# A change to a kernel

A Trainium2 kernel in raw Bass. Each change is traced through the code before it is run; then its result is given, and at the end why.

## The inputs

From the reference program:

~~~python
kernel_name = 'mk_gnn_preln_d1_gnn_r8_e717e5'
_drawn_inputs = setup_inputs
def setup_inputs(seed: int=0):
    np.random.seed(seed)
    _w = jnp.asarray
    def _rec_inputs():
        import jax
        import jax.numpy as jnp
        _gk = jax.random.key(seed)
        x = -0.0003713 + 1 * jax.random.normal(jax.random.fold_in(_gk, 1), (6250, 128), jnp.float32)
        _s = jax.random.randint(jax.random.fold_in(_gk, 2), (100000,), 0, 6250, jnp.int32)
        _d = jax.random.randint(jax.random.fold_in(_gk, 3), (100000,), 0, 6250, jnp.int32)
        _loop = jnp.arange(6250, dtype=jnp.int32)
        src = jnp.concatenate([_s, _d, _loop])
        dst = jnp.concatenate([_d, _s, _loop])
        _o = jnp.argsort(dst, stable=True)
        src = src[_o]
        dst = dst[_o]
        edge_attr_64 = 0.000155561 + 1.00019 * jax.random.normal(jax.random.fold_in(_gk, 11), (206250, 64), jnp.float32)
        return (x, src, dst, edge_attr_64)
    x, src, dst, edge_attr_64 = _rec_inputs()
    def _L0_gnn_setup():
        import jax, jax.numpy as jnp
        import numpy as np
        N, E, D, ED = (12500, 75000, 128, 64)
        RMS_EPS = 1.1920929e-07
        DEG_POWER = 0.5
        key = jax.random.key(seed)
        ks = jax.random.split(key, 12)
        s = 0.05
        return {'x': jax.random.normal(ks[0], (N, D), jnp.float32), 'edge_index': jax.random.randint(ks[1], (2, E), 0, N, jnp.int32), 'edge_attr': jax.random.normal(ks[2], (E, ED), jnp.float32), 'W1n': jax.random.normal(ks[3], (D, D), jnp.float32) * s, 'b1n': jnp.zeros((D,), jnp.float32), 'W2n': jax.random.normal(ks[4], (D, D), jnp.float32) * s, 'b2n': jnp.zeros((D,), jnp.float32), 'W1e': jax.random.normal(ks[5], (ED, D), jnp.float32) * s, 'b1e': jnp.zeros((D,), jnp.float32), 'W2e': jax.random.normal(ks[6], (D, D), jnp.float32) * s, 'b2e': jnp.zeros((D,), jnp.float32), 'gin_eps': jnp.float32(0.0), 'rms_w': jnp.ones((D,), jnp.float32)}
    _L0_gnn_all = _L0_gnn_setup()
    _L0_gnn_in = {k: v for k, v in _L0_gnn_all.items() if k in ('W1n', 'b1n', 'W2n', 'b2n', 'W1e', 'b1e', 'W2e', 'b2e', 'gin_eps', 'rms_w')}
    del _L0_gnn_all
    return {'x': x, 'src': src, 'dst': dst, 'edge_attr_64': edge_attr_64, 'L0_gnn_W1n': _L0_gnn_in['W1n'], 'L0_gnn_b1n': _L0_gnn_in['b1n'], 'L0_gnn_W2n': _L0_gnn_in['W2n'], 'L0_gnn_b2n': _L0_gnn_in['b2n'], 'L0_gnn_W1e': _L0_gnn_in['W1e'], 'L0_gnn_b1e': _L0_gnn_in['b1e'], 'L0_gnn_W2e': _L0_gnn_in['W2e'], 'L0_gnn_b2e': _L0_gnn_in['b2e'], 'L0_gnn_gin_eps': _L0_gnn_in['gin_eps'], 'L0_gnn_rms_w': _L0_gnn_in['rms_w']}
def setup_inputs(seed=0):
    import zlib
    import numpy as np
    out = dict(_drawn_inputs(seed))
    spreads = {'L0_gnn_b1n': (0.0, 1.396),
     'L0_gnn_b2n': (0.0, 0.606),
     'L0_gnn_b1e': (0.0, 2.0),
     'L0_gnn_b2e': (0.0, 2.0),
     'L0_gnn_rms_w': (1.0, 0.2)}
    factors = {'edge_attr_64': 8.0, 'L0_gnn_W1e': 8.0, 'L0_gnn_W2e': 3.995}
    for name, (base, spread) in spreads.items():
        noise = np.random.default_rng([zlib.crc32(name.encode()), seed]).standard_normal(out[name].shape)
        drawn = base * np.exp(spread * noise) if base else spread * noise
        out[name] = jnp.asarray(drawn.astype(out[name].dtype))
    for name, factor in factors.items():
        out[name] = (out[name] * factor).astype(out[name].dtype)
    return out
~~~

## The kernel

This version passes the check below. Parts that the changes do not touch are left out, as marked.

~~~python
import concourse.bass as bass
from concourse import mybir
from contextlib import ExitStack
F32 = mybir.dt.float32
F16 = mybir.dt.float16
BF16 = mybir.dt.bfloat16
I32 = mybir.dt.int32
U8 = mybir.dt.uint8
ALU = mybir.AluOpType
ACT = mybir.ActivationFunctionType
AX = mybir.AxisListType
N, E, D, ED = 6250, 206250, 128, 64
NB = 128
NBLK = -(-N // NB)
NP = 128 * NBLK
OUT_PARTS = [(0, 112), (112, N // NBLK)]
PREST = N - N // NBLK * NBLK
WIN = 128
# ... lines 19 to 25 left out
RL = 3
GROUP_AT = [0, 5, 10, 14]
S = -(-E // (128 * TS))
# ... lines 29 to 34 left out
GW = 32
CW = NBLK * W
XC = TD * W
# ... lines 38 to 40 left out
LB = 6
LK = 2 * NBLK
SCALE_S = 2.0 ** 15
ROW = 1 + D
XW = ROW + D
SLICE = 7
DVE_SLICES = 5
J = 2 * S
DIV, SHIFT = 2675, 17
assert all(n * DIV >> SHIFT == n // NBLK and n * DIV < 2 ** 24 for n in range(NB * NBLK))
ACCW = N + 2 * WIN
ROWP = -(-S * TD * 128 // 128)
MASKED = -4096.0
MID = (W - 1) / 2
MASKS = 6
EPS_LN = 1e-5
EPS_RMS = 1.1920929e-07
def build(nc, t):
    ctx = ExitStack()
    with ctx:
        def sb(name, shape, dt=F32):
            return ctx.enter_context(nc.sbuf_tensor(name, shape, dt))
# ... lines 63 to 68 stand in the diff
        rel_s = sb("rel_s", [128, S, TS])
        rel_d = sb("rel_d", [128, S, TD])
        lo_h = sb("lo_h", [128, S, TD], F16)
        iota_l = sb("iota_l", [128, 128, LB], F16)
        hi_f = sb("hi_f", [128, S, TD])
        code = sb("code", [128, S, TD])
        s_parts = sb("s_parts", [128, LK], F16)
        off = sb("off", [128, 3, S])
# ... lines 77 to 85 left out
        w1n = sb("w1n", [D, D])
        w2n = sb("w2n", [D, D])
        b1n = sb("b1n", [D, 1])
        b2e_col = sb("b2e_col", [D, 1])
        b2e_b = sb("b2e_b", [128, D])
        rmsw_b = sb("rmsw_b", [128, D])
        eps1 = sb("eps1", [128, 1])
        bias_split = sb("bias_split", [128, 2, 4 * D], BF16)
        ones_bf = sb("ones_bf", [128, 128], BF16)
        zeros_bf = sb("zeros_bf", [1, 128], BF16)
        ident = sb("ident", [128, 128])
# ... lines 97 to 103 left out
        ones = sb("ones", [128, 128])
        stat = sb("stat", [128, 6, NBLK])
# ... lines 106 to 114 left out
        bank2 = [ctx.enter_context(nc.psum_tensor(f"bank{2 * i}_{2 * i + 1}", [128, 1024], F32)) for i in range(4)]
        bank = [bank2[i // 2][:, i % 2 * 512:i % 2 * 512 + 512] for i in range(8)]
        T16 = t_words[:, :].bitcast(F16).rearrange("p (k f) -> p k f", k=NBLK)
        o = [0]
        def take(*dims):
            size = 1
            for d in dims:
                size *= d
            o[0] += size
            assert o[0] <= 29056, o[0]
            return arena[:, o[0] - size:o[0]]
        x_sb = take(NBLK, D).rearrange("p (k d) -> p k d", k=NBLK)
        rows = take(NBLK, ROW).rearrange("p (k d) -> p k d", k=NBLK)
        epilogue_from = o[0]
        work = take(NBLK * D)
        scaled_rows = work.rearrange("p (k d) -> p k d", k=NBLK)
# ... lines 131 to 136 stand in the diff
        q = [0]
        def temp(width):
            q[0] += width
            assert q[0] <= NBLK * D
            return t_words[:, q[0] - width:q[0]]
        dst_e, heads = temp(S * TS), temp(S * TS)
        src_d = hi_f[:, :, :].rearrange("p s t -> p (s t)")
        src_row, src_row16 = temp(ROWP), temp(-(-ROWP // 4)).bitcast(U8)[:, 0:ROWP]
# ... lines 145 to 150 left out
        def split_sems(names, scope):
            return [sem(n, scope) for n in names.split()]
        slices = [(k, min(k + SLICE, NBLK)) for k in range(0, NBLK, SLICE)]
        halves = [(0, 4 * SLICE), (4 * SLICE, NBLK)]
        def per_node(ap, p0=0, p1=128):
            return ap[p0 * NBLK:p1 * NBLK, :].rearrange("(p k) d -> p k d", k=NBLK)
# ... lines 157 to 173 left out
        loop.low_b = take(2 * TD * 128 // 4).bitcast(U8).rearrange("p (u e) -> p u e", u=2)
        loop.low_t = take(RL * 2 * 128 // 2).bitcast(F16).rearrange("p (r t e) -> p r t e", r=RL, t=2)
        loop.code_oh = take(2 * 2 * (CW + 1) // 2).bitcast(F16).rearrange("p (u t c) -> p u t c", u=2, t=2)
        loop.low_oh = take(2 * LB * 128 // 2).bitcast(F16).rearrange("p (u n t) -> p u n t", u=2, t=LB)
        loop.sel_d = take(TD, GW).rearrange("p (t w) -> p t w", t=TD)
        loop.sel_g = take(TG, GW).rearrange("p (t w) -> p t w", t=TG)
        loop.s_d = take(2, TD).rearrange("p (u t) -> p u t", u=2)
        loop.place = take(3, WIN).rearrange("p (a n) -> p a n", a=3)
        loop.sum_g = take(2 * D)
        loop.sum_d = take(D)
        loop.sum_x = take(D)
        loop.turned = take(2 * WIN)
        loop.picked = take(2 * LK)
# ... lines 187 to 196 stand in the diff
            def _(sp):
                sp.dma_start(dst_e.bitcast(I32), t["dst_e"]).then_inc(dst_in, 16)
                sp.dma_start(heads.bitcast(I32), t["heads"].broadcast_to((128, S * TS))).then_inc(heads_in, 16)
                sp.dma_start(head_off.bitcast(I32), t["head_off"]).then_inc(edge_in, 16)
                sp.dma_start(base_b.bitcast(I32), t["base"].broadcast_to((128, 2 * S))).then_inc(edge_in, 16)
                for to, of in [(parts_f[:, 0, 0, :], t["b1e"]), (parts_f[:, 0, 1, :], t["b2n"]),
                               (b2e_b[:, :], t["b2e"].broadcast_to((128, D)))]:
# ... lines 204 to 206 left out
                weights = [
                    (w1n[:, :], t["W1n"]), (w1e[0:ED, :], t["W1e"]), (w1e[ED:2 * ED, :], t["W1e"]), (w2e[:, :], t["W2e"]),
                    (w2n[:, :], t["W2n"]), (rmsw_b[:, :], t["rms_w"].broadcast_to((128, D))),
# ... lines 210 to 215 left out
                for half in range(2):
                    for b in range(2):
                        for m in range(3):
                            row = half * ED + m
                            sp.dma_start(bias_split[row:row + 1, b, :].rearrange("o (g d) -> o g d", d=D),
                                         parts[:, b, m, :].unsqueeze(1).broadcast_to((1, 4, D))).then_inc(split_in, 16)
                sp.wait_ge(low_src_ready, 1)
                sp.dma_start(low_src.rearrange("s e -> (s e)").rearrange("(p r) -> p r", p=128), src_row16).then_inc(low_src_out, 16)
                sp.wait_ge(s_written, 1)
                sp.wait_ge(based, len(slices))
# ... lines 226 to 231 stand in the diff
                sp.wait_ge(stored, 16)
            @block.scalar
            def _(act):
                for j, (k0, k1) in enumerate(slices):
                    act.dma_start(x_sb[:, k0:k1, :], per_node(t["x"])[:, k0:k1, :]).then_inc(x_in[j], 16)
                act.wait_ge(consts, 4)
                nc.scalar.activation(iota_rep, iota[:, :].unsqueeze(2).broadcast_to((128, 128, J)), ACT.Copy).then_inc(repeated, 1)
                for j, (k0, k1) in enumerate(slices):
                    if k0 >= halves[1][0]:
                        act.wait_ge(x_in[j], 16)
                        for k in range(k0, k1):
                            ins = nc.scalar.activation(rows[:, k, 1:ROW], x_sb[:, k, :], ACT.Copy, accum_out=stat[:, 0, k:k + 1])
                ins.then_inc(summed_x, 1)
                act.wait_ge(mean_ready, 1)
                for k in range(*halves[1]):
                    ins = nc.scalar.activation(rows[:, k, 1:ROW], x_sb[:, k, :], ACT.Square, bias=stat[:, 1, k:k + 1],
                                               accum_out=stat[:, 2, k:k + 1])
                ins.then_inc(summed_sq, 1)
                def root(out, of, k):
                    act.wait_ge(squared, k)
                    nc.scalar.activation(out, of, ACT.Sqrt).then_inc(root_ready, 1)
                root(stat[:, 3, :], stat[:, 2, :], 1)
                act.wait_ge(scale_ready, 1)
                for j, (k0, k1) in enumerate(slices):
                    for k in range(k0, k1):
                        ins = nc.scalar.activation(rows[:, k, 1:ROW], x_sb[:, k, :], ACT.Relu, bias=stat[:, 4, k:k + 1],
# ... lines 258 to 263 stand in the diff
                    nc.scalar.activation(scaled_rows[:, k, :], rows[:, k, 1:ROW], ACT.Copy, scale=stat[:, 0, k:k + 1]).then_inc(scaled_late, 1)
                for j, (k0, k1) in enumerate(slices):
                    if j < DVE_SLICES:
                        act.wait_ge(scaled, j + 1)
                    else:
                        act.wait_ge(scaled_late, k1 - slices[DVE_SLICES][0])
                    nc.scalar.activation(T16[:, k0:k1, 0:D], scaled_rows[:, k0:k1, :], ACT.Copy).then_inc(high_part, 1)
            @block.gpsimd
            def _(pool):
# ... lines 273 to 276 left out
                nc.gpsimd.memset(ones[:, :], 1.0).then_inc(consts, 1)
# ... lines 278 to 295 left out
                for j, (k0, k1) in enumerate(slices):
                    pool.wait_ge(normed, j + 1)
                    nc.gpsimd.tensor_tensor(rows[:, k0:k1, 1:ROW], rows[:, k0:k1, 1:ROW],
                                            b2e_b[:, :].unsqueeze(1).broadcast_to((128, k1 - k0, D)), ALU.add).then_inc(based, 1)
                pool.wait_ge(deg_done, 1)
                nc.gpsimd.memset(acc[:, :], 0.0)
            @block.tensor
            def _(pe):
                pe.wait_ge(consts, 4)
                pe.wait_ge(found, 1)
                for j in range(5):
                    mm = nc.tensor.matmul(bank[4][:, 0:1], ones_bf[:, :], outside[:, j:j + 1], start=j == 0, stop=j == 4)
                mm.then_inc(total_ready, 1)
                pe.wait_ge(w_in, 16 * 9)
                nc.tensor.matmul(bank[6][:, 0:1], w1n[:, :], b2e_col[:, :], start=True, stop=True).then_inc(b1n_ps, 1)
                def degree_pass(p):
                    pe.wait_ge(oh_ready, p + 1)
                    for j in range(J):
                        mm = nc.tensor.matmul(bank[5][0:XC, j:j + 1], tile_oh[:, j, :, :].rearrange("p w t -> p (w t)"), ones_bf[:, 0:1],
                                              start=True, stop=True)
                    mm.then_inc(counted, 1)
                    pe.wait_ge(spread_ready, p + 1)
                    for j in range(J):
                        mm = nc.tensor.matmul(bank[7][:, 0:NBLK], low_of[0:XC, :, j], high_of[0:XC, :, j], start=False, stop=j == J - 1,
                                              skip_group_check=True)
                    mm.then_inc(placed, 1)
                pe.wait_ge(zeros_ready, 1)
                nc.tensor.matmul(bank[7][:, 0:NBLK], zeros_bf[:, :], zeros_bf[:, 0:NBLK], start=True, stop=True).then_inc(placed, 1)
                pe.wait_ge(npass_ready, 1)
# ... lines 325 to 330 stand in the diff
                def step(ins):
                    n[0] += 1
                    ins.then_inc(dve, 1)
                    v.wait_ge(dve, n[0])
                nc.vector.memset(ones_bf[:, :], 1.0)
                nc.vector.memset(outside[:, :], 0.0)
                nc.vector.memset(zeros_bf[:, :], 0.0).then_inc(zeros_ready, 1)
                v.wait_ge(consts, 1)
                pos_i = stat[:, 5, 0:4].bitcast(I32)
                nc.vector.tensor_scalar(stat[:, 5, 4:5], part_f[:, :], 9363.0, None, ALU.mult)
                nc.vector.tensor_copy(pos_i[:, 2:3], part_f[:, :])
                step(nc.vector.tensor_scalar(stat[:, 5, 5:6], part_f[:, :], 3641.0, None, ALU.mult))
# ... lines 343 to 370 left out
                for j, (limit, op) in enumerate(((W / 2, ALU.is_gt), (0.0, ALU.is_lt), (0.0, ALU.is_lt),
                                                 (float(WIN - GW + 1), ALU.is_ge), (float(GW - W), ALU.is_gt))):
                    ins = nc.vector.tensor_scalar(outside[:, j:j + 1], extreme[:, j:j + 1], limit, None, op)
                ins.then_inc(found, 1)
# ... lines 375 to 392 left out
                def statistics(j):
                    v.wait_ge(x_in[j], 16)
                    for k in range(*slices[j]):
                        ins = nc.vector.bn_stats(bn[:, k, :], x_sb[:, k, :])
# ... lines 397 to 437 left out
                def degree_pass(p):
                    m = [0]
                    def pass_step(ins):
                        m[0] += 1
                        ins.then_inc(deg_step, 1)
                        v.wait_ge(deg_step, p * 6 + m[0])
                    rel_t = rel.rearrange("p (j t) -> p j t", t=TD)
                    for w in range(W):
                        ins = nc.vector.tensor_scalar(tile_oh[:, :, w, :], rel_t, float(w) - MID, None, ALU.is_equal)
                    ins.then_inc(oh_ready, 1)
# ... lines 448 to 454 left out
                    v.wait_ge(placed, p + 1)
# ... lines 456 to 460 left out
                    nc.vector.tensor_tensor(high_of[0:XC, :, :], high_of[0:XC, :, :],
                                            nid_h[0:XC, 2, :].unsqueeze(1).broadcast_to((XC, NBLK, J)), ALU.mult).then_inc(spread_ready, 1)
# ... lines 463 to 470 left out
                for (out, _), (a, h) in zip(by_group(rel_flat, heads), by_group(dst_e, heads)):
                    ins = nc.vector.tensor_tensor(out, a, h, ALU.subtract)
                ins.then_inc(rel_s_ready, 1)
# ... lines 474 to 491 left out
                nc.vector.tensor_copy(src_row16, row_i).then_inc(low_src_ready, 1)
                step(nc.vector.tensor_copy(flat[1], times_i))
                step(nc.vector.scalar_tensor_tensor(out=flat[2], in0=flat[1], scalar=-float(NBLK), in1=src_d, op0=ALU.mult, op1=ALU.add))
                v.wait_ge(placed, n_pass + 1)
                nc.vector.tensor_scalar(deg[:, :], bank[7][:, 0:NBLK], 1.0, None, ALU.max).then_inc(squared, 1)
                inverse_root(stat[:, 1, :], deg[:, :], stat[:, 0, :])
                nc.vector.tensor_copy(rows[:, :, 0], stat[:, 1, :]).then_inc(s_written, 1)
                nc.vector.tensor_scalar(stat[:, 2, :], stat[:, 1, :], SCALE_S, None, ALU.mult).then_inc(deg_done, 1)
                v.wait_ge(based, len(slices))
                step(nc.vector.tensor_scalar(stat[:, 0, :], stat[:, 1, :], x_scale[:, 0:1], None, ALU.mult))
                v.sem_inc(scale_s, 1)
                for j, (k0, k1) in enumerate(slices[:DVE_SLICES]):
                    nc.vector.tensor_tensor(scaled_rows[:, k0:k1, :], rows[:, k0:k1, 1:ROW],
                                            stat[:, 0, k0:k1].unsqueeze(2).broadcast_to((128, k1 - k0, D)),
                                            ALU.mult).then_inc(scaled, 1)
                step(nc.vector.tensor_copy(s_parts[:, 0:NBLK], stat[:, 2, :]))
                nc.vector.tensor_tensor(s_parts[:, NBLK:LK], stat[:, 2, :], s_parts[:, 0:NBLK], ALU.subtract)
                v.wait_ge(b1n_ps, 1)
                step(nc.vector.tensor_scalar(eps1[:, :], eps1[:, :], 1.0, None, ALU.add))
                step(nc.vector.tensor_scalar(stat[:, 5, 0:1], bank[6][:, 0:1], eps1[:, 0:1], None, ALU.mult))
                nc.vector.tensor_tensor(b1n[:, :], b1n[:, :], stat[:, 5, 0:1], ALU.subtract)
                for j, (k0, k1) in enumerate(slices):
                    v.wait_ge(high_part, j + 1)
                    nc.vector.tensor_tensor(T16[:, k0:k1, D:2 * D], scaled_rows[:, k0:k1, :], T16[:, k0:k1, 0:D], ALU.subtract)
                v.wait_ge(split_in, 16 * 12)
        n_pass = nc.values_load(npass_i[0:1, 1:2], min_val=1, max_val=NPASS)
        with nc.Fori(0, n_pass) as _:
# ... lines 519 to 675 stand in the diff
    nc.all_engine_barrier()
    for s in sems:
        nc.sync.sem_clear(s)
    nc.all_engine_barrier()
def fetched(c, i):
    first, n = UNITS_G[i]
    return [j for j in range(first, first + n) if (c * TS + TILE_G[j]) * 128 < E]
def landings(c, u, i):
    return sum(16 * len(fetched(b, i)) for b in range(u, c + 1, 2))
def live(c):
    return not isinstance(c, int) or 0 <= c < S
def steps(eng, one):
# ... lines 688 to 702 left out
def load_first(sp, t, loop, low_src, loaded):
    for c in range(2):
        sp.dma_start(loop.idx[:, c, :], t["src_g"][c, :, :]).then_inc(loaded, 16)
        sp.dma_start(loop.low_b[:, c, :], low_src[c:c + 1, :].broadcast_to((128, TD * 128))).then_inc(loaded, 16)
    sp.wait_ge(loaded, 64)
def edge_pass(nc, t, loop, table, low_src, T16, acc, rel_s, rel_d, lo_h, iota_l, hi_f, code, s_parts, off, base_f, base_i,
# ... lines 709 to 712 left out
    sum_g, sum_d, sum_x, turned = loop.sum_g, loop.sum_d, loop.sum_x, loop.turned
    with ExitStack() as st:
        def sem(name):
            return st.enter_context(nc.semaphore(name))
        every = []
        def known(name):
            every.append(sem(name))
            return every[-1]
        codes_ready = known("codes_ready")
        first_in = known("first_in")
# ... lines 723 to 754 left out
        with nc.Block() as block:
            @block.sync
            def _(sp):
                def one(c, u):
                    if not live(c):
                        return
                    def attributes(q):
                        if c >= 2:
                            sp.wait_ge(z_ps, (c - 2) * U + (q + 1) * (U // AP))
                        pairs = slice(q * (TS // 2 // AP), (q + 1) * (TS // 2 // AP))
                        sp.dma_start(attr[:, u, pairs, :], t["attr"][c, :, pairs, :]).then_inc(attr_in[u][q], 16)
                    if c < 2:
                        for q in range(AP):
                            attributes(q)
                        return
                    sp.wait_ge(low_t_ready, (c - 1) * UL)
                    sp.dma_start(low_b[:, u, :], low_src[c:c + 1, :].broadcast_to((128, TD * 128))).then_inc(low_in[u], 16)
                    attributes(0)
                    attributes(1)
                    for i in range(UG):
                        sp.wait_ge(gathered[u][i], landings(c - 2, u, i))
                    sp.dma_start(idx[:, u, :], t["src_g"][c, :, :]).then_inc(idx_in[u], 16)
                    attributes(2)
                steps(sp, one)
                sp.wait_ge(low_t_ready, S * UL)
                for c in (S - 2, S - 1):
                    for i in range(UG):
                        sp.wait_ge(gathered[c % 2][i], landings(c, c % 2, i))
                load_first(sp, t, loop, low_src, first_in)
            @block.gpsimd
            def _(pool):
                def one(c, u):
                    if not live(c):
                        return
                    if c >= 2:
                        pool.wait_ge(idx_in[u], (c - u) * 8)
                    for i in range(UG):
                        if not (isinstance(c, int) and c < 2):
                            pool.wait_ge(summed_g, (c - 2) * UG + (i + 1))
                            pool.sem_inc(slot_free, 1)
                        for j in fetched(c, i):
                            nc.gpsimd.indirect_dma_start(
                                out=edge_rows[:, u, j, 0:ROW], out_offset=None, in_=table,
                                in_offset=bass.IndirectOffsetOnAxis(ap=idx[:, u, j:j + 1], axis=0)).then_inc(gathered[u][i], 16)
                steps(pool, one)
                for u in range(2):
                    for i in range(UG):
                        pool.wait_ge(gathered[u][i], landings(S - 1, u, i))
                nc.gpsimd.dma_reset()
            @block.tensor
            def _(pe):
                def edge_mlp(c, u, k):
# ... lines 807 to 814 left out
                    for j in range(2):
                        for odd in range(2):
                            rowsof = slice(odd * ED, odd * ED + ED)
                            at = odd * 512 + j * D
                            mm = nc.tensor.matmul(z_bank[:, at:at + D], attr[rowsof, u, 2 * k + j, :], w1e[rowsof, :],
                                                  start=False, stop=j == 1)
                    mm.then_inc(z_ps, 1)
                def look(c, k):
# ... lines 823 to 825 left out
                    for j in range(2):
                        mm = nc.tensor.matmul(look_ps[:, j * LK:(j + 1) * LK], low_t[:, k % RL, j, :], s_parts[:, :],
                                              start=True, stop=True)
                    mm.then_inc(looked, 1)
                def sum_dense(c, k):
# ... lines 831 to 836 left out
                    for g in range(n):
                        mm = nc.tensor.matmul(sum_d_ps[g * GW:(g + 1) * GW, :], sel_d[:, first + g, :], r_d[:, first + g, :],
                                              start=k == 0, stop=k == UD - 1 - g // 2, tile_position=(0, g * GW))
                    mm.then_inc(summed_d, 1)
                def sum_gathered(c, u, i):
# ... lines 842 to 846 left out
                    for g in range(n):
                        mm = nc.tensor.matmul(sum_g_ps[g * GW:(g + 1) * GW, :], sel_g[:, first + g, :], edge_rows[:, u, first + g, 1:XW],
                                              start=i == g // 2, stop=i == UG - 1, tile_position=(0, g * GW))
                    mm.then_inc(summed_g, 1)
                def count_pair(c, u, p):
# ... lines 852 to 854 left out
                    for j in range(2):
                        mm = nc.tensor.matmul(pair_bank[:, j * 512:j * 512 + CW], low_oh[:, (u + 2 * p // LB) % 2, :, 2 * p % LB + j], code_oh[:, (u + p) % 2, j, 0:CW],
                                              start=True, stop=True)
                    mm.then_inc(pair_ps, 1)
                def spread_rows(c, u, b):
# ... lines 860 to 863 left out
                    for k in range(b * HB, min(NBLK, b * HB + HB)):
                        mm = nc.tensor.matmul(x_sum[0:XC, 0:2 * D], strip[:, u, k, :], T16[:, k, :],
# ... lines 866 to 885 left out
                def one(c, u):
                    for k in range(U):
                        if live(c):
                            edge_mlp(c, u, k)
                        if live(c + 1):
                            look(c + 1, k)
                        if live(c - 1) and 1 <= k < 8:
                            spread_rows(c - 1, 1 - u, k - 1)
                        if live(c):
                            count_pair(c, u, k)
                        if live(c - 2) and k == 2:
                            window_gathered(c - 2)
                            window_dense(c - 2)
                        if live(c - 1) and k < UG:
                            sum_gathered(c - 1, 1 - u, k)
                        if live(c - 1) and k == 6:
                            turn(c - 1)
                        if live(c) and k >= U - 4:
                            sum_dense(c, k - (U - 4))
                            if k == U - 1:
                                sum_dense(c, UD - 1)
# ... lines 907 to 909 left out
                def relu(c, u, k):
                    act.wait_ge(z_ps, c * U + (k + 1))
                    z = z_bank[:, :].rearrange("p (o h j d) -> p o h j d", o=2, h=2, d=D)[:, :, 0, :, :]
                    mine = []
                    if k <= UD - 1:
                        first, n = UNITS_D[k]
                        if not (isinstance(c, int) and c < 1):
                            act.wait_ge(summed_d, (c - 1) * UD + (k + 1))
                        mine.append((r_d[:, first:first + n, :], z[:, :, 0:n // 2, :]))
                    if k >= UD - 1:
                        first, n = UNITS_G[k - (UD - 1)]
                        if not (isinstance(c, int) and c < 2):
                            act.wait_ge(summed_g, (c - 2) * UG + (k - (UD - 1) + 1))
                        mine.append((edge_rows[:, u, first:first + n, ROW:XW], z[:, :, 2 - n // 2:2, :]))
                    for out, of in mine:
                        ins = nc.scalar.activation(out.rearrange("p (j o) d -> p o j d", o=2), of, ACT.Relu)
                    ins.then_inc(r_ready, 1)
# ... lines 927 to 934 left out
                def one(c, u):
                    if live(c - 1):
                        act.wait_ge(summed_d, c * UD)
                        if not (isinstance(c, int) and c < 2):
                            act.wait_ge(turned_ps, c - 1)
                        nc.scalar.activation(sum_d, sum_d_ps, ACT.Copy).then_inc(sum_d_ready, 1)
                    for k in range(U):
                        if live(c - 1) and k == 5:
                            act.wait_ge(summed_g, c * UG)
                            if not (isinstance(c, int) and c < 2):
                                act.wait_ge(win_g_ps, c - 1)
                            nc.scalar.activation(sum_g, sum_g_ps, ACT.Copy).then_inc(sum_g_ready, 1)
                        if live(c - 1) and k == 7:
                            act.wait_ge(turned_ps, c)
                            if not (isinstance(c, int) and c < 2):
                                act.wait_ge(win_d_ps, c - 1)
                            nc.scalar.activation(turned, turned_bank, ACT.Copy).then_inc(turned_ready, 1)
                        if live(c):
                            relu(c, u, k)
                            if k < NA:
                                keep_counts(c, u, k)
# ... lines 956 to 965 left out
                def pair(c, u, p):
                    if not (isinstance(c, int) and c * NA + p < 2):
                        v.wait_ge(pair_ps, c * NA + (p - 1))
                    if 2 * p % LB == 0:
                        here = lo_h[:, column(c), 2 * p:2 * p + LB]
                        if not isinstance(c, int):
                            here = here.rearrange("p o t -> p (o t)")
                        nc.vector.tensor_tensor(low_oh[:, (u + 2 * p // LB) % 2, :, :], here.unsqueeze(1).broadcast_to((128, 128, LB)),
                                                iota_l[:, :, :], ALU.is_equal)
                    for j in range(2):
                        ins = nc.vector.tensor_scalar(code_oh[:, (u + p) % 2, j, 0:CW], iota_c[:, :], code[:, column(c), 2 * p + j:2 * p + j + 1],
                                                      None, ALU.is_equal)
                    ins.then_inc(pair_ready, 1)
# ... lines 979 to 1133 left out
~~~

## The check

Each version is built for the chip and then run in the instruction-level simulator with its race detector on. The run must end, and the outputs must be finite and agree with the reference within bounds. A version can fail by a data race, a semaphore race, a deadlock, NaN or inf, wrong values, a read of memory that it has not written, or a refusal by the build. The simulator fills memory that was never written with NaN and refuses most reads of bytes that still belong to an earlier tile. The race detector takes semaphore waits and drains, with what follows from them, as order. Queue order serves between TensorE's matmuls and transposes, except in the row-tile case below; on another engine it does not order a compute instruction's write after an earlier compute instruction's read, whatever the distance. It also counts as data races, when nothing orders them, two engines on one PSUM bank and 32-partition quadrant, reads included; two matmuls from different row tiles of one tiling mode into one bank and quadrant; and two Pool instructions in which different Q7 cores both read or both write the same 16 partitions, the cores being counted from each operand's start partition. A wait on an engine's compute instruction covers its earlier compute instructions. Most reads of SBUF or PSUM bytes last written under another tensor's name are refused, padding included.

## Change 1, to the kernel above

~~~diff
--- before.py
+++ after.py
@@ -63,6 +63,7 @@
         def sem(name, scope=ctx):
             return scope.enter_context(nc.semaphore(name))
         table = nc.dram_tensor("node_rows", (NP, ROW), F32).ap()
+        s_kp = nc.dram_tensor("s_kp", (1, NBLK, NB), F32).ap()
         low_src = nc.dram_tensor("low_src", (S, TD * 128), U8).ap()
         acc = sb("acc", [128, ACCW])
         t_words = sb("t_words", [128, NBLK * D])
@@ -131,6 +132,7 @@
         tile_oh = work[:, 0:J * XC // 2].bitcast(BF16).rearrange("p (j w t) -> p j w t", w=W, t=TD)
         low_of = take(128 * J // 2).bitcast(BF16).rearrange("p (n j) -> p n j", j=J)
         high_of = take(NBLK * J // 2).bitcast(BF16).rearrange("p (n j) -> p n j", j=J)
+        s_rows = acc[:, ACCW - NB:ACCW]
         iota_rep = acc[:, 0:128 * J // 2].bitcast(BF16).rearrange("p (n j) -> p n j", j=J)
         parts_f = take(2 * 2 * D)[0:1, :].rearrange("p (v b d) -> p v b d", v=2, b=2)
         parts = take(3 * 2 * D // 2)[0:1, :].bitcast(BF16).rearrange("p (b m d) -> p b m d", b=2, m=3)
@@ -187,10 +189,10 @@
         with ExitStack() as st:
             (dst_in, edge_in, src_in, w_in, bias_in, split_in, consts, dve, scale_ready, normed, based, found, total_ready,
              heads_in, repeated, npass_ready, masked, rel_ready, rel_s_ready, b1n_ps, parts_ready, oh_ready, counted, spread_ready,
-             placed, deg_step, deg_done, zeros_ready, squared, root_ready, summed_x, mean_ready, summed_sq, low_src_ready, low_src_out, s_written, stored, first_in, scaled, scaled_late, scale_s, high_part) = split_sems(
+             placed, deg_step, deg_done, zeros_ready, squared, root_ready, summed_x, mean_ready, summed_sq, low_src_ready, low_src_out, s_written, s_turned, s_kept, s_out, stored, first_in, scaled, scaled_late, scale_s, high_part) = split_sems(
                 "dst_in edge_in src_in w_in bias_in split_in consts dve_step scale_ready normed based found total_ready "
                 "heads_in repeated npass_ready masked rel_ready rel_s_ready b1n_ps parts_ready oh_ready counted spread_ready "
-                "placed deg_step deg_done zeros_ready squared root_ready summed_x mean_ready summed_sq low_src_ready low_src_out s_written stored_rows first_loads scaled_part scaled_late scale_s high_part", st)
+                "placed deg_step deg_done zeros_ready squared root_ready summed_x mean_ready summed_sq low_src_ready low_src_out s_written s_turned s_kept s_out stored_rows first_loads scaled_part scaled_late scale_s high_part", st)
             x_in = [sem(f"x_in{j}", st) for j in range(len(slices))]
             block = st.enter_context(nc.Block())
             @block.sync
@@ -226,6 +228,9 @@
                 sp.dma_start(per_node(table), rows[:, :, :]).then_inc(stored, 16)
                 sp.wait_ge(low_src_out, 16)
                 load_first(sp, t, loop, low_src, first_in)
+                sp.wait_ge(s_kept, 1)
+                sp.dma_start(s_kp[0, :, :], s_rows[0:NBLK, :]).then_inc(s_out, 16)
+                sp.wait_ge(s_out, 16)
                 sp.wait_ge(split_in, 16 * 12)
                 sp.wait_ge(low_src_out, 16)
                 sp.wait_ge(w_in, 16 * len(weights))
@@ -258,6 +263,8 @@
                                                    scale=stat[:, 3, k:k + 1])
                     ins.then_inc(normed, 1)
                 root(stat[:, 1, :], deg[:, :], 2)
+                act.wait_ge(s_turned, 1)
+                nc.scalar.activation(s_rows[0:NBLK, :], bank[3][0:NBLK, 0:NB], ACT.Copy).then_inc(s_kept, 1)
                 act.wait_ge(low_src_out, 16)
                 act.wait_ge(scale_s, 1)
                 for k in range(slices[DVE_SLICES][0], NBLK):
@@ -325,6 +332,8 @@
                 n_pass = pe.value_load(npass_i[0:1, 0:1], min_val=1, max_val=NPASS)
                 with pe.Fori(0, n_pass) as p:
                     degree_pass(p)
+                pe.wait_ge(s_written, 1)
+                nc.tensor.transpose(bank[3][0:NBLK, 0:NB], stat[:, 1, :], ident[:, :]).then_inc(s_turned, 1)
             @block.vector
             def _(v):
                 n, n_roots = [0], [0]
@@ -519,157 +528,165 @@
             edge_pass(nc, t, loop, table, low_src, T16, acc, rel_s, rel_d, lo_h, iota_l, hi_f, code, s_parts, off, base_f, base_i,
                       x_scale, w1e, w2e, bias_split, ones_bf, iota, iota_s, iota_c, iota_h, part_f, bank, bank2)
         with ExitStack() as st:
-            (staged, turned, scaled, combined, combT_ps, combT_ready, hidden_ps, hidden_ready, mlp_ps, out_ready,
-             squared, ms_ready, rms_ready, inverse, normed, y_ready, stored, rows_in, rest_in, x_in) = split_sems(
-                "staged turned scaled_sums combined combT_ps combT_ready hidden_ps hidden_ready mlp_ps out_ready "
-                "squared ms_ready rms_ready inverse normed_out y_ready stored_out rows_in rest_in x_back", st)
-            block = st.enter_context(nc.Block())
+            (h_turned, weighted, combined, hidden_ps, hidden_ready, mlp_ps, out_ready,
+             squared, ms_ready, rms_ready, inverse, normed, y_ready, stored) = split_sems(
+                "h_turned weighted combined hidden_ps hidden_ready mlp_ps out_ready "
+                "squared ms_ready rms_ready inverse normed_out y_ready stored_out", st)
             G = 4
             GROUPS = -(-NBLK // G)
-            def pair():
-                return take(2, G, NB).rearrange("p (u g n) -> p u g n", u=2, g=G)
+            CHUNK = 2
+            CHUNKS = -(-GROUPS // CHUNK)
+            s_in, rows_in, x_in = [[sem(f"{n}_back{q}", st) for q in range(CHUNKS)] for n in ("s", "rows", "x")]
+            block = st.enter_context(nc.Block())
             o[0] = epilogue_from
-            stage, comb, combT, hidT, squares = pair(), pair(), pair(), pair(), pair()
-            turned_b, combT_b, hidden_b, mlp_b = [[bank[2 * i + u][:, :].rearrange("p (g n) -> p g n", g=G) for u in range(2)]
-                                                  for i in range(4)]
-            norm = sb("norm", [128, 3, 2, G])
+            comb = take(4, G, NB).rearrange("p (u g n) -> p u g n", u=4, g=G)
+            hidT, squares = [take(2, G, NB).rearrange("p (u g n) -> p u g n", u=2, g=G) for _ in range(2)]
+            hT_b, hidden_b, mlp_b = [[bank[2 * i + u][:, :].rearrange("p (g n) -> p g n", g=G) for u in range(2)] for i in range(3)]
+            s_b = t_words[:, :].rearrange("p (k n) -> p k n", n=NB)
+            agg = acc[:, 0:NP].rearrange("f (p k) -> f k p", k=NBLK)
+            norm = sb("norm", [128, 3, 4, G])
             def blocks(e):
-                return NBLK - e * G if isinstance(e, int) and e == GROUPS - 1 else G
+                return min(NBLK, e * G + G) - e * G
             def cols(e):
-                return bass.ds(e * G, blocks(e))
+                return slice(e * G, e * G + blocks(e))
             def live(e):
-                return not isinstance(e, int) or 0 <= e < GROUPS
-            LAG = 3
-            LOOP = (2, (GROUPS - 2) // 2)
-            def chunks(eng, one, between=None):
-                for s in range(2 * LOOP[0]):
-                    one(s, s % 2)
-                if between:
-                    between()
-                with eng.Fori(*LOOP) as i:
-                    for u in range(2):
-                        one(2 * i + u, u)
-                for s in range(2 * LOOP[1], GROUPS + LAG):
-                    one(s, s % 2)
+                return 0 <= e < GROUPS
+            @block.tensor
+            def _(pe):
+                def turn_rows(e):
+                    u, n = e % 2, blocks(e)
+                    pe.wait_ge(rows_in[e // CHUNK], 16)
+                    if e >= 2:
+                        pe.wait_ge(combined, e - 1)
+                    for g in range(n):
+                        mm = nc.tensor.transpose(hT_b[u][:, g, :], rows[:, e * G + g, 1:ROW], ident[:, :])
+                    mm.then_inc(h_turned, 1)
+                def hidden(e):
+                    u, n = e % 2, blocks(e)
+                    pe.wait_ge(combined, e + 1)
+                    if e >= 2:
+                        pe.wait_ge(hidden_ready, e - 1)
+                    nc.tensor.matmul(hidden_b[u][:, 0:n, :], w1n[:, :], comb[:, e % 4, 0:n, :], start=True, stop=True).then_inc(hidden_ps, 1)
+                def mlp(e):
+                    u, n = e % 2, blocks(e)
+                    pe.wait_ge(hidden_ready, e + 1)
+                    if e >= 2:
+                        pe.wait_ge(out_ready, e - 1)
+                    nc.tensor.matmul(mlp_b[u][:, 0:n, :], ones_bf[0:ED, :], bias_split[0:ED, 1, 0:n * D], start=True, stop=False)
+                    for g in range(n):
+                        mm = nc.tensor.matmul(mlp_b[u][:, g, :], hidT[:, u, g, :], w2n[:, :], start=False, stop=g == n - 1)
+                    mm.then_inc(mlp_ps, 1)
+                for s in range(GROUPS + 2):
+                    if live(s):
+                        turn_rows(s)
+                    if live(s - 1):
+                        hidden(s - 1)
+                    if live(s - 2):
+                        mlp(s - 2)
             @block.scalar
             def _(act):
-                def to_stage(e, u):
-                    n = blocks(e)
-                    nc.scalar.activation(stage[:, u, 0:n, :], acc[:, 0:NB * NBLK].rearrange("f (p k) -> f k p", k=NBLK)[:, cols(e), :],
-                                         ACT.Copy).then_inc(staged, 1)
-                def one(s, u):
-                    if live(s - 2):
-                        e = s - 2
-                        act.wait_ge(out_ready, e + 1)
-                        for g in range(blocks(e)):
-                            blk = bass.ds(e * G + g, 1)
-                            ins = nc.scalar.activation(squares[:, u, g, :], rows[:, blk, 1:ROW].rearrange("p o d -> p (o d)"),
-                                                       ACT.Square, accum_out=norm[:, 0, u, g:g + 1])
-                        ins.then_inc(squared, 1)
+                def relu(e):
+                    u, n = e % 2, blocks(e)
+                    act.wait_ge(hidden_ps, e + 1)
+                    if e >= 2:
+                        act.wait_ge(mlp_ps, e - 1)
+                    nc.scalar.activation(hidT[:, u, 0:n, :], hidden_b[u][:, 0:n, :], ACT.Relu, bias=b1n[:, 0:1]).then_inc(hidden_ready, 1)
+                def square(e):
+                    act.wait_ge(out_ready, e + 1)
+                    for g in range(blocks(e)):
+                        ins = nc.scalar.activation(squares[:, e % 2, g, :], rows[:, e * G + g, 1:ROW], ACT.Square,
+                                                   accum_out=norm[:, 0, e % 4, g:g + 1])
+                    ins.then_inc(squared, 1)
+                def root(e):
+                    here = norm[:, 1, e % 4, 0:blocks(e)]
+                    act.wait_ge(ms_ready, e + 1)
+                    nc.scalar.activation(here, here, ACT.Sqrt).then_inc(rms_ready, 1)
+                for s in range(GROUPS + 4):
+                    if live(s - 3):
+                        square(s - 3)
                     if live(s - 1):
-                        n = blocks(s - 1)
-                        act.wait_ge(hidden_ps, s)
-                        nc.scalar.activation(hidT[:, 1 - u, 0:n, :], hidden_b[1 - u][:, 0:n, :], ACT.Relu,
-                                             bias=b1n[:, 0:1]).then_inc(hidden_ready, 1)
-                    if live(s):
-                        n = blocks(s)
-                        act.wait_ge(combT_ps, s + 1)
-                        nc.scalar.activation(combT[:, u, 0:n, :], combT_b[u][:, 0:n, :], ACT.Copy).then_inc(combT_ready, 1)
-                    if live(s + 1):
-                        to_stage(s + 1, 1 - u)
-                    if live(s - 2):
-                        act.wait_ge(ms_ready, s - 1)
-                        nc.scalar.activation(norm[:, 1, u, 0:blocks(s - 2)], norm[:, 1, u, 0:blocks(s - 2)], ACT.Sqrt).then_inc(rms_ready, 1)
-                to_stage(0, 0)
-                chunks(act, one, lambda: act.wait_ge(rest_in, 16))
-            @block.tensor
-            def _(pe):
-                def one(s, u):
-                    if live(s):
-                        pe.wait_ge(staged, s + 1)
-                        for g in range(blocks(s)):
-                            mm = nc.tensor.transpose(turned_b[u][:, g, :], stage[:, u, g, :], ident[:, :])
-                        mm.then_inc(turned, 1)
-                    if live(s - 1):
-                        m = blocks(s - 1)
-                        pe.wait_ge(combT_ready, s)
-                        nc.tensor.matmul(hidden_b[1 - u][:, 0:m, :], w1n[:, :], combT[:, 1 - u, 0:m, :], start=True,
-                                         stop=True).then_inc(hidden_ps, 1)
-                    if live(s):
-                        pe.wait_ge(combined, s + 1)
-                        for g in range(blocks(s)):
-                            mm = nc.tensor.transpose(combT_b[u][:, g, :], comb[:, u, g, :], ident[:, :])
-                        mm.then_inc(combT_ps, 1)
-                    if live(s - 1):
-                        pe.wait_ge(hidden_ready, s)
-                        if not (isinstance(s, int) and s < 3):
-                            pe.wait_ge(out_ready, s - 2)
-                        nc.tensor.matmul(mlp_b[1 - u][:, 0:m, :], ones_bf[0:ED, :], bias_split[0:ED, 1, 0:m * D], start=True, stop=False)
-                        for g in range(m):
-                            mm = nc.tensor.matmul(mlp_b[1 - u][:, g, :], hidT[:, 1 - u, g, :], w2n[:, :], start=False, stop=g == m - 1)
-                        mm.then_inc(mlp_ps, 1)
-                chunks(pe, one)
+                        relu(s - 1)
+                    if live(s - 3):
+                        root(s - 3)
             @block.vector
             def _(v):
-                def one(s, u):
+                def combine(e):
+                    u, n = e % 2, blocks(e)
+                    v.wait_ge(h_turned, e + 1)
+                    v.wait_ge(weighted, e + 1)
+                    nc.vector.scalar_tensor_tensor(out=comb[:, e % 4, 0:n, :], in0=hT_b[u][:, 0:n, :], scalar=eps1[:, 0:1],
+                                                   in1=comb[:, e % 4, 0:n, :], op0=ALU.mult, op1=ALU.add).then_inc(combined, 1)
+                def finish(e):
+                    n = blocks(e)
+                    v.wait_ge(rms_ready, e + 1)
+                    nc.vector.reciprocal(norm[:, 2, e % 4, 0:n], norm[:, 1, e % 4, 0:n]).then_inc(inverse, 1)
+                    v.wait_ge(inverse, e + 1)
+                    for g in range(n):
+                        out = rows[:, e * G + g, 1:ROW]
+                        ins = nc.vector.scalar_tensor_tensor(out=out, in0=out, scalar=norm[:, 2, e % 4, g:g + 1], in1=rmsw_b[:, :],
+                                                             op0=ALU.mult, op1=ALU.mult)
+                    ins.then_inc(normed, 1)
+                def mean_square(e):
+                    n = blocks(e)
+                    v.wait_ge(squared, e + 1)
+                    nc.vector.tensor_scalar(norm[:, 1, e % 4, 0:n], norm[:, 0, e % 4, 0:n], 1.0 / D, EPS_RMS,
+                                            ALU.mult, ALU.add).then_inc(ms_ready, 1)
+                def residual(e):
+                    u, n = e % 2, blocks(e)
+                    v.wait_ge(mlp_ps, e + 1)
+                    nc.vector.tensor_tensor(rows[:, cols(e), 1:ROW], mlp_b[u][:, 0:n, :], rows[:, cols(e), 1:ROW],
+                                            ALU.add).then_inc(out_ready, 1)
+                for s in range(GROUPS + 5):
+                    if live(s):
+                        combine(s)
+                    if live(s - 4):
+                        finish(s - 4)
+                    if live(s - 3):
+                        mean_square(s - 3)
                     if live(s - 2):
-                        m = blocks(s - 2)
-                        v.wait_ge(mlp_ps, s - 1)
-                        nc.vector.tensor_tensor(rows[:, cols(s - 2), 1:ROW], mlp_b[u][:, 0:m, :], rows[:, cols(s - 2), 1:ROW],
-                                                ALU.add).then_inc(out_ready, 1)
-                    if live(s):
-                        n = blocks(s)
-                        v.wait_ge(turned, s + 1)
-                        nc.vector.tensor_tensor(comb[:, u, 0:n, :], turned_b[u][:, 0:n, :],
-                                                rows[:, cols(s), 0:1].broadcast_to((128, n, D)), ALU.mult).then_inc(scaled, 1)
-                        v.wait_ge(scaled, s + 1)
-                        nc.vector.scalar_tensor_tensor(out=comb[:, u, 0:n, :], in0=rows[:, cols(s), 1:ROW], scalar=eps1[:, 0:1],
-                                                       in1=comb[:, u, 0:n, :], op0=ALU.mult, op1=ALU.add).then_inc(combined, 1)
-                    if live(s - 2):
-                        v.wait_ge(squared, s - 1)
-                        nc.vector.tensor_scalar(norm[:, 1, u, 0:m], norm[:, 0, u, 0:m], 1.0 / D, EPS_RMS,
-                                                ALU.mult, ALU.add).then_inc(ms_ready, 1)
-                    if live(s - LAG):
-                        e = s - LAG
-                        v.wait_ge(rms_ready, e + 1)
-                        nc.vector.reciprocal(norm[:, 2, 1 - u, 0:blocks(e)], norm[:, 1, 1 - u, 0:blocks(e)]).then_inc(inverse, 1)
-                        v.wait_ge(inverse, e + 1)
-                        for g in range(blocks(e)):
-                            blk = bass.ds(e * G + g, 1)
-                            out = rows[:, blk, 1:ROW].rearrange("p o d -> p (o d)")
-                            ins = nc.vector.scalar_tensor_tensor(out=out, in0=out, scalar=norm[:, 2, 1 - u, g:g + 1], in1=rmsw_b[:, :],
-                                                                 op0=ALU.mult, op1=ALU.mult)
-                        ins.then_inc(normed, 1)
-                v.wait_ge(rows_in, 16)
-                chunks(v, one, lambda: v.wait_ge(rest_in, 16))
+                        residual(s - 2)
             @block.gpsimd
             def _(pool):
-                pool.wait_ge(x_in, 16)
-                def one(e):
+                def weigh(e):
+                    n = blocks(e)
+                    pool.wait_ge(s_in[e // CHUNK], 16)
+                    if e >= 4:
+                        pool.wait_ge(hidden_ps, e - 3)
+                    nc.gpsimd.tensor_tensor(comb[:, e % 4, 0:n, :], agg[:, cols(e), :], s_b[:, cols(e), :], ALU.mult).then_inc(weighted, 1)
+                def add_x(e):
+                    pool.wait_ge(x_in[e // CHUNK], 16)
                     pool.wait_ge(normed, e + 1)
                     nc.gpsimd.tensor_tensor(x_sb[:, cols(e), :], x_sb[:, cols(e), :], rows[:, cols(e), 1:ROW],
                                             ALU.add).then_inc(y_ready, 1)
-                with pool.Fori(0, GROUPS - 1) as e:
-                    one(e)
-                one(GROUPS - 1)
+                for e in range(2):
+                    weigh(e)
+                for s in range(GROUPS + 5):
+                    if live(s + 2):
+                        weigh(s + 2)
+                    if live(s - 4):
+                        add_x(s - 4)
             @block.sync
             def _(sp):
-                near = 2 * LOOP[0] * G
-                for k0, k1, loaded in ((0, near, rows_in), (near, NBLK, rest_in)):
-                    sp.dma_start(rows[:, k0:k1, :], per_node(table)[:, k0:k1, :]).then_inc(loaded, 16)
-                sp.dma_start(x_sb[:, :, :], per_node(t["x"])).then_inc(x_in, 16)
-                def store(cols):
+                def load(q):
+                    here = slice(q * CHUNK * G, min(NBLK, (q + 1) * CHUNK * G))
+                    sp.dma_start(s_b[:, here, :], s_kp[:, here, :].broadcast_to((128, here.stop - here.start, NB))).then_inc(s_in[q], 16)
+                    sp.dma_start(rows[:, here, :], per_node(table)[:, here, :]).then_inc(rows_in[q], 16)
+                def load_x(q):
+                    here = slice(q * CHUNK * G, min(NBLK, (q + 1) * CHUNK * G))
+                    sp.dma_start(x_sb[:, here, :], per_node(t["x"])[:, here, :]).then_inc(x_in[q], 16)
+                load(0)
+                for q in range(CHUNKS):
+                    if q + 1 < CHUNKS:
+                        load(q + 1)
+                    load_x(q)
+                for e in range(GROUPS):
+                    sp.wait_ge(y_ready, e + 1)
                     for p0, p1 in OUT_PARTS:
-                        sp.dma_start(per_node(t["out"], p0, p1)[:, cols, :], x_sb[p0:p1, cols, :]).then_inc(stored, 16)
-                with sp.Fori(0, GROUPS - 1) as e:
-                    sp.wait_ge(y_ready, e + 1)
-                    store(bass.ds(e * G, G))
-                p = OUT_PARTS[-1][1]
-                sp.dma_start(t["out"][p * NBLK:N, :].unsqueeze(0), x_sb[p:p + 1, 0:PREST, :]).then_inc(stored, 16)
-                sp.wait_ge(y_ready, GROUPS)
-                last = (GROUPS - 1) * G
-                store(slice(last, NBLK))
-                sp.wait_ge(stored, 16 * (2 * GROUPS + 1))
+                        sp.dma_start(per_node(t["out"], p0, p1)[:, cols(e), :], x_sb[p0:p1, cols(e), :]).then_inc(stored, 16)
+                    if e * G < PREST:
+                        p, k0, k1 = OUT_PARTS[-1][1], e * G, min(PREST, e * G + G)
+                        sp.dma_start(t["out"][p * NBLK + k0:p * NBLK + k1, :].unsqueeze(0), x_sb[p:p + 1, k0:k1, :]).then_inc(stored, 16)
+                sp.wait_ge(stored, 16 * (2 * GROUPS + -(-PREST // G)))
 class LoopBuffers:
     pass
 def clear(nc, sems):
~~~

### Trace

**1. Hunks in order.**
- Adds the DRAM tensor `s_kp` (1, 49, 128).
- Adds the view `s_rows = acc[:, ACCW - NB:ACCW]`, the last 128 columns of `acc`.
- Adds semaphores `s_turned`, `s_kept`, `s_out`, with names in matching positions.
- Prologue SP: waits `s_kept`, stores `s_rows[0:NBLK, :]` to `s_kp`, waits `s_out` 16.
- Prologue ACT: waits `s_turned`, copies `bank[3][0:49, 0:128]` into `s_rows`.
- Prologue PE: waits `s_written`, transposes `stat[:, 1, :]` into `bank[3]`.
- Epilogue: rewritten. `comb` has four slots, `hidT` and `squares` two; banks 0/1, 2/3 and 4/5 serve `hT_b`, `hidden_b` and `mlp_b`. `s_b` lies in `t_words`, `agg` views `acc`, and loads are chunked over seven semaphores of each of three kinds. All loops are unrolled.

**2. Numbers.** NBLK = ceil(6250/128) = 49, NP = 6272, ACCW = 6250 + 256 = 6506. `s_rows` is columns 6378 to 6505, so it does not meet `agg`, which stops at 6272. `iota_rep` occupies the start of `acc`: 128·J/2 = 128·S floats. The tail's distance from it depends on S, whose TS is in a left-out line. GROUPS = 13, CHUNKS = 7, OUT_PARTS rows go to 6250//49 = 127, and PREST = 6250 − 6223 = 27.

**3. New transpose in the prologue.** Input `stat[:, 1, :]` is [128, 49] in SBUF, the identity is [128, 128], and the output [49, 128] is fp32 in PSUM. Legal. Is the input ready? DVE does `inverse_root(stat[:, 1, :], ...)` and then `tensor_copy(rows[:, :, 0], stat[:, 1, :]).then_inc(s_written, 1)`; PE waits `s_written` 1, and a wait on a compute instruction covers that engine's earlier compute instructions. The later printed DVE lines write `stat` rows 2, 0 and 5, not row 1. The users of `bank[3]` in the prologue, if any, are in left-out lines; nothing is concluded about them.

**4. ACT copy into `s_rows`.** `act.wait_ge(s_turned, 1)` orders it after the transpose. Source is PSUM, destination SBUF, 49 partitions from 0: legal. Does the added wait close a cycle? ACT first does `root(stat[:, 1, :], deg[:, :], 2)`, which lets DVE finish `inverse_root` and raise `s_written`; PE then transposes. No DVE step before `s_written` needs ACT's later work. SP reaches `s_kept` after its store of `table` and `load_first`, and neither waits on the new copy. No cycle.

**5. Who else touches the tail of `acc` in this block?** Pool ends with:
`pool.wait_ge(deg_done, 1)`
`nc.gpsimd.memset(acc[:, :], 0.0)`
This line is not in the diff, so it still clears all 6506 columns, 6378 to 6505 included. What orders it against the ACT copy? `deg_done` is raised by DVE on `tensor_scalar(stat[:, 2, :], stat[:, 1, :], SCALE_S, ...)`, directly after the instruction that raises `s_written`. That wait was enough for the former uses of `acc` (`iota_rep`, read by the degree work). The chains are now:
- DVE `s_written` → PE transpose → `s_turned` → ACT write of `s_rows` → `s_kept` → SP DMA read → `s_out`.
- DVE `deg_done` → Pool memset of `acc`.

They part at DVE. Pool waits on none of `s_turned`, `s_kept`, `s_out`. ACT and SP wait on nothing that Pool raises after the memset, because the memset carries no increment. `based`, which SP waits on, is raised by Pool's earlier additions and so does not cover the memset.

**6. Could another edge order them by accident?** Before the copy ACT waits on `squared` 2 and `s_turned`; both come from DVE or PE work that does not depend on the memset. In the other direction, Pool's last waits are `normed` (ACT's ReLU outputs, which precede `root(..., 2)` in ACT's program) and `deg_done`. DVE's progress to `deg_done` depends on ACT's second root, which is still before the copy. So the copy is covered by neither. The end of the block comes after both. Overlap in bytes: partitions 0 to 48, columns 6378 to 6505, written by ACT and by Pool, and read by the SP DMA.

**7. Effect.** If the memset lands after ACT's write and before the DMA read, `s_kp` holds zeros and the aggregate is lost. If it lands first, the values are right, but `acc` keeps nonzero values in its tail. Either way two writes and a write against a DMA read are unordered. The Trainium skill's overview calls the engines independent processors that synchronize only through semaphores, so relative lengths supply no order.

**8. Epilogue, PE and PSUM.** `turn_rows(2)` writes bank 0 after `combined` ≥ 1, DVE's read for e = 0. `hidden(2)` writes bank 2 after `hidden_ready` ≥ 1; `mlp(2)` writes bank 4 after `out_ready` ≥ 1. In a middle trip, e = 6, the waits are 5, 5 and 5, each naming trip 4. At e = 12, n = 1 and the matmuls cover 128 columns. `comb` slot e % 4 is rewritten by Pool after `hidden_ps` ≥ e − 3, the hidden matmul of e − 4. These close.

**9. Epilogue, `rows` and `norm`.** `residual(e)` rewrites `rows` after `mlp_ps` e + 1, which covers the transposes that read them. `finish(e)` writes after `rms_ready` e + 1, which covers ACT's squares. `mean_square(e)` rewrites the `norm[:, 1]` slot last read by `reciprocal` of e − 4. At DVE step s, `finish(s - 4)` has waited `inverse` s − 3 and `mean_square(s - 3)` reuses trip s − 7, so it is ordered. Accumulator slot e % 4 is rewritten after `out_ready` e + 1, past `mean_square(e - 4)`.

**10. Deadlock, legality and counts.** At step s DVE needs PE `turn_rows(s)` and `mlp(s - 2)`, and ACT's `root(s - 4)` from its step s − 1. That ACT step needs DVE `mean_square(s - 4)`, from DVE step s − 1. PE's `mlp(s - 2)` needs `relu(s - 2)`, also ACT step s − 1. No cycle. Pool's operands are all SBUF. Stores: 26 + 7 = 33; `e * G < 27` holds for e = 0 to 6, seven times, matching ceil(27/4) = 7. Arena: 12593 + 2048 + 1024 + 1024 floats, well under 29056. `s_kp` is written and confirmed by `s_out` 16 before the epilogue reads it.

**11. Weighing.** The rewritten epilogue holds in the printed lines. The fault comes earlier, in the prologue: `s_rows` lies inside `acc`, which Pool's memset clears after `deg_done` alone. The missing edge exists on every schedule, so the race detector should report ACT's write or SP's DMA read against the Pool memset before any value comparison. Wrong values are possible but rank behind it. The forecast is a data race.

Verdict before the run: it fails with a data race (chance of passing: 4 in 100).

### Result

The version failed with a data race.

~~~text
RaceCondition: Single-core race (core 0)
WRITE(acc) without proper synchronization with prior op WRITE(acc) which is Pool instruction #26, but this WRITE is only synchronized with Pool instructions through #15.
Prior Instruction I-290 :  PL Memset wait:S[deg_done]>=1 out=[dt.float32@acc_set:[[6506, 128], [1, 6506]]] mode=Const constant=0 
Current Instruction I-213 : ACT Activation wait:S[s_turned]>=1 out=[dt.float32@acc_set+6378:[[6506, 49], [1, 128]]] in=[dt.float32@bank2_3_set+512:[[1024, 49], [1, 128]], 0, 1, 0] func=ActivationFunctionType.Copy  update:S[s_kept]++1
~~~

## Trying a fix

Step 5 found this fault. Pool memset I-290, waiting only `deg_done`, and ACT copy I-213, waiting `s_turned`, both write `acc` from column 6378; ACT is synchronized with Pool only through #15, not #26. The clear has to wait until the DMA into `s_kp` has landed: `s_out` 16.

~~~diff
--- before.py
+++ after.py
@@ -306,4 +306,5 @@
                                             b2e_b[:, :].unsqueeze(1).broadcast_to((128, k1 - k0, D)), ALU.add).then_inc(based, 1)
                 pool.wait_ge(deg_done, 1)
+                pool.wait_ge(s_out, 16)
                 nc.gpsimd.memset(acc[:, :], 0.0)
             @block.tensor
~~~

`s_out` 16 follows the DMA read, which follows `s_kept` and so the ACT write; the memset then comes after both and leaves the tail of `acc` zero. SP needs only `based` and earlier signals from Pool in the printed lines, so no cycle arises. `deg_done` stays for `iota_rep`. The remaining risk is an unseen user of `bank[3]` in the prologue or a second fault in the rewritten epilogue, both rated small. Chance of passing: 84 in 100.

The patched version passed the check.

The pass confirms that waiting for `s_out` 16 before the memset removes the race in the simulator; the patched version was not run on a chip. The cause's "both write `acc` from column 6378" is inexact: the memset starts at column 0. The patch cures the fault. SP issues the `s_kp` DMA only after its waits for `low_src_out` and for the loads of `load_first`, so the memset now waits for those as well. Placing `s_rows` outside `acc` would be another mend.

## Why change 1 failed

The check's rule decides the case: only semaphore waits and drains, with what follows from them, order two engines. Before the change, ACT's only printed write of `acc` in this block was the early copy into `iota_rep`, which raises `repeated`, and no printed DMA of the block read `acc`.

A chip could be harmed. The Trainium skill's overview says that engines run in parallel and synchronize only through semaphores. A memset landing between the copy and the DMA read would send zeros to `s_kp`, and the epilogue would weight by them (not run).

The trace in hindsight. Step 5 decided it, and step 6 ruled out an accidental order. Step 3 left other prologue uses of `bank[3]` open because those lines are left out; the patched version keeps the transpose there and passes, which settles it for the simulator. The same pass supports the epilogue reasoning of steps 8 to 10, since the patch leaves the epilogue untouched.

To carry over. When a change borrows the tail of a larger buffer as scratch, list every other access in that block that touches the borrowed bytes, a whole-buffer memset included. For each one, find the waits or drains that order it against the scratch write and, if it writes, against the reads of the scratch too.
